# A change to a kernel

A Trainium2 kernel in raw Bass. Each change is traced through the code before it is run; then its result is given, and at the end why.

## The inputs

From the reference program:

~~~python
kernel_name = 'mk_gnn_resnorm_d2_gnn_r8_6564ee'
_drawn_inputs = setup_inputs
def setup_inputs(seed: int=0):
    np.random.seed(seed)
    _w = jnp.asarray
    def _rec_inputs():
        import jax
        import jax.numpy as jnp
        _gk = jax.random.key(seed)
        x = -0.000202 + 1 * jax.random.normal(jax.random.fold_in(_gk, 1), (12500, 256), jnp.float32)
        src = jax.random.randint(jax.random.fold_in(_gk, 2), (200000,), 0, 12500, jnp.int32)
        dst = jax.random.randint(jax.random.fold_in(_gk, 3), (200000,), 0, 12500, jnp.int32)
        _o = jnp.argsort(dst, stable=True)
        src = src[_o]
        dst = dst[_o]
        return (x, src, dst)
    x, src, dst = _rec_inputs()
    def _L0_gnn_setup():
        import jax, jax.numpy as jnp
        import numpy as np
        N_NODES = 3125
        N_EDGES = 50000
        D = 256
        key = jax.random.key(seed)
        k1, k2, k3, k4, k5 = jax.random.split(key, 5)
        feat = jax.random.normal(k1, (N_NODES, D), dtype=jnp.float32)
        src = jax.random.randint(k2, (N_EDGES,), 0, N_NODES, dtype=jnp.int32)
        dst = jax.random.randint(k3, (N_EDGES,), 0, N_NODES, dtype=jnp.int32)
        a = float(np.sqrt(6.0 / (D + D)))
        W1 = jax.random.uniform(k4, (D, D), minval=-a, maxval=a, dtype=jnp.float32)
        W2 = jax.random.uniform(k5, (D, D), minval=-a, maxval=a, dtype=jnp.float32)
        b = jnp.zeros((D,), dtype=jnp.float32)
        return {'feat': feat, 'W1': W1, 'W2': W2, 'b': b, 'src': src, 'dst': dst}
    _L0_gnn_all = _L0_gnn_setup()
    _L0_gnn_in = {k: v for k, v in _L0_gnn_all.items() if k in ('W1', 'W2', 'b')}
    del _L0_gnn_all
    def _L1_gnn_setup():
        import jax, jax.numpy as jnp
        import numpy as np
        N_NODES = 12500
        N_EDGES = 200000
        IN_DIM = 256
        OUT_DIM = 256
        key = jax.random.key(seed)
        k1, k2, k3 = jax.random.split(key, 3)
        x = jax.random.normal(k1, (N_NODES, IN_DIM), dtype=jnp.float32)
        limit = 0.1 * np.sqrt(6.0 / (IN_DIM + OUT_DIM))
        W = jax.random.uniform(k2, (OUT_DIM, IN_DIM), dtype=jnp.float32, minval=-limit, maxval=limit)
        b = jnp.zeros((OUT_DIM,), dtype=jnp.float32)
        edge_index = jax.random.randint(k3, (2, N_EDGES), 0, N_NODES, dtype=jnp.int64)
        return {'x': x, 'W': W, 'b': b, 'edge_index': edge_index}
    _L1_gnn_all = _L1_gnn_setup()
    _L1_gnn_in = {k: v for k, v in _L1_gnn_all.items() if k in ('W', 'b')}
    del _L1_gnn_all
    return {'x': x, 'src': src, 'dst': dst, 'L0_gnn_W1': _L0_gnn_in['W1'], 'L0_gnn_W2': _L0_gnn_in['W2'], 'L0_gnn_b': _L0_gnn_in['b'], 'L1_gnn_W': _L1_gnn_in['W'], 'L1_gnn_b': _L1_gnn_in['b']}
def setup_inputs(seed=0):
    import zlib
    import numpy as np
    out = dict(_drawn_inputs(seed))
    spreads = {'L0_gnn_b': (0.0, 0.8), 'L1_gnn_b': (0.0, 0.1)}
    factors = {'L0_gnn_W2': 3.893}
    for name, (base, spread) in spreads.items():
        noise = np.random.default_rng([zlib.crc32(name.encode()), seed]).standard_normal(out[name].shape)
        drawn = base * np.exp(spread * noise) if base else spread * noise
        out[name] = jnp.asarray(drawn.astype(out[name].dtype))
    for name, factor in factors.items():
        out[name] = (out[name] * factor).astype(out[name].dtype)
    return out
~~~

## The kernel

This version passes the check below. Parts that the changes do not touch are left out, as marked.

~~~python
import concourse.bass as bass
from concourse import mybir
from contextlib import ExitStack
F32, BF16, I32 = mybir.dt.float32, mybir.dt.bfloat16, mybir.dt.int32
ALU = mybir.AluOpType
ACT = mybir.ActivationFunctionType
AX = mybir.AxisListType
P = 128
D = 256
KF = D // P
NODES = 12500
EDGES = 200000
NW = -(-NODES // P)
NPAD = NW * P
LAST_ROWS = NODES - (NW - 1) * P
ROUNDS = NW // 2
U = 32
TILES = ROUNDS * U
GT = 8
GR = U // GT
GROUPS = TILES // GT
DW = D + 1
PITCH = 264
ACC_W = NW + 1
BLOCKS = -(-TILES // P)
FULL_TILES = EDGES // P
LAST_EDGES = EDGES - FULL_TILES * P
LAST_BLOCK_TILES = TILES - (BLOCKS - 1) * P
PAD_SRC = NPAD - 1
PAD_DST = NODES
HB = 16
SB = 7
STEP_BATCHES = 69
STEP_TILES = 480
SRC_BATCHES = (TILES - STEP_TILES) // HB
HI = NW
GPB = P // GT
LAST_K = 1
FIND_K = 0
FIND_U = 8
TURN_U = 24
LAST_TURN_U = 18
LAST_MIX_U = 20
ENDS = ROUNDS - 1
AHEAD = 3
HOTS = 4
SUMS = 4
QT = U // 4
FINAL = -(-EDGES // P) - (ROUNDS - 1) * U
X_CHUNKS = [(w, w + 7) for w in range(0, NW, 7)]
KEPT = 6
KEPT_ROUNDS = ROUNDS - 2
KEPT_TILES = KEPT * KEPT_ROUNDS
UNIT = 3
KEPT_UNITS = KEPT_TILES // UNIT
UNITS = U * PITCH // (UNIT * D)
X_EVERY = 4
BASES_AT = 78
NAT_AT = NW * D - 4 * BLOCKS * P
KE = KEPT * P
DUMP = NPAD
LOOP_FIRST, LOOP_END = 2, ROUNDS - 1
def gnn(nc, x, src, dst, w1, w2, b0, wl, b1, out):
    table = [nc.dram_tensor("scaled_x", (NPAD, D), F32, kind="Internal").ap(),
             nc.dram_tensor("x1", (NPAD, D), F32, kind="Internal").ap()]
    kept = nc.dram_tensor("kept_rows", (KEPT_ROUNDS, P, KEPT * D), F32, kind="Internal").ap()
    base_dram = nc.dram_tensor("group_bases", (BLOCKS * GPB,), I32, kind="Internal").ap()
    sums_dram = [nc.dram_tensor(f"sums{n}", (NPAD + P, DW), F32, kind="Internal").ap() for n in range(2)]
    with ExitStack() as ctx:
        def sb(name, shape, dt=F32):
            return ctx.enter_context(nc.sbuf_tensor(name, shape, dt))
        def sem(name):
            return ctx.enter_context(nc.semaphore(name))
        big = sb("big", [P, ACC_W * DW])
        acc = big[:, :].rearrange("p (w f) -> p w f", w=ACC_W)
        x_all = big[:, 0:NW * D].rearrange("p (w f) -> p w f", w=NW)
        ring = sb("ring", [P, U, PITCH])
# ... lines 78 to 130 left out
        b0_s = sb("b0_s", [P, D])
        b1_s = sb("b1_s", [P, D])
        x_t = [sb(f"x_t{n}", [P, D]) for n in range(2)]
        a_t = [sb(f"a_t{n}", [P, 2, KF, P]) for n in range(2)]
        out_t = [sb(f"out_t{n}", [P, D]) for n in range(2)]
# ... lines 136 to 138 left out
        x_now = [x_t[n][:, :] for n in range(2)]
        x_last = [sums_space[:, n * D:(n + 1) * D] for n in range(2)]
        mask_last = sb("mask_last", [P, 2])
        wl_s = [a_t[n][:, 0, :, :] for n in range(2)]
        e = [sb(f"e{n}", [P, D]) for n in range(2)]
        step_rows = [e[n][:, 0:HI] for n in range(2)]
        scal = sb("scal", [P, 8])
        pair = [scal[:, 2 * n:2 * n + 2] for n in range(4)]
        stats = sb("stats", [P, 2, 6])
        mv = sb("mv", [P, 2, 2])
        banks = ctx.enter_context(nc.psum_tensor("banks", [P, 8, 512], F32))
        def group_sum(buf):
            return banks[:, buf, 0:DW]
        hist = banks[:, 4, 0:HI]
        step_sums = banks[:, 3, 0:HI]
        turned = [banks[:, 4 + s, :] for s in range(2)]
        project = [banks[:, 6, s * D:(s + 1) * D] for s in range(2)]
        project_last = [banks[:, 0, s * D:(s + 1) * D] for s in range(2)]
        found = banks[:, 4:6, 0:UNIT * NW].rearrange("p b (t n) -> p b t n", t=UNIT)
        lane_row = banks[:, 7, 0:P]
        consts_made = sem("consts_made")
        edges_loaded = [sem(f"edges_loaded{n}") for n in range(2)]
        edges_padded = sem("edges_padded")
        weights_loaded = sem("weights_loaded")
# ... lines 163 to 215 left out
        stored = [sem(f"stored{n}") for n in range(2)]
# ... lines 217 to 221 left out
        projected = sem("projected")
        square_ready = sem("square_ready")
# ... lines 224 to 239 left out
        def group_no(layer, i, k):
            return layer * GROUPS + i * GR + k
        def node_no(layer, m):
            return layer * ROUNDS + m
        @block.sync
        def _(sp):
# ... lines 246 to 259 left out
            def load_x_chunk(first, end):
                if end * D > NAT_AT:
                    sp.wait_ge(x_padded, 1)
                whole = min(end, NW - 1)
                sp.dma_start(x_all[:, first:whole, :],
                             x[first * P:whole * P, :].rearrange("(w p) f -> p w f", p=P)).then_inc(x_loaded, 16)
                if end == NW:
                    sp.dma_start(x_all[0:LAST_ROWS, NW - 1, :], x[(NW - 1) * P:NODES, :]).then_inc(x_loaded, 16)
            def load_weights():
                sp.dma_start(w1_s[:, :, :], w1.rearrange("(k p) n -> p k n", p=P)).then_inc(weights_loaded, 16)
                sp.dma_start(w2_s[:, :, :], w2.rearrange("(k p) n -> p k n", p=P)).then_inc(weights_loaded, 16)
                sp.dma_start(wl_s[0].rearrange("p a b -> p (a b)"), wl[0:P, :]).then_inc(weights_loaded, 16)
                sp.dma_start(wl_s[1].rearrange("p a b -> p (a b)"), wl[P:D, :]).then_inc(weights_loaded, 16)
                sp.dma_start(b0_s[:, :], b0.rearrange("(a n) -> a n", a=1).to_broadcast([P, D])).then_inc(weights_loaded, 16)
                sp.dma_start(b1_s[:, :], b1.rearrange("(a n) -> a n", a=1).to_broadcast([P, D])).then_inc(weights_loaded, 16)
            def pass_bases():
                sp.wait_ge(bases_made, 1)
                sp.dma_start(base_dram.rearrange("(b j) -> b j", b=BLOCKS), gmin_i[:, :]).then_inc(bases_stored, 16)
                sp.wait_ge(bases_stored, 16)
                sp.dma_start(base_row[:, :], base_dram.rearrange("(a n) -> a n", a=1)).then_inc(bases_loaded, 16)
            def store_kept(n):
                place, half = n % UNITS, n % (KEPT // UNIT)
                sp.wait_ge(early_in[place], 16 * UNIT * (n // UNITS + 1))
                sp.dma_start(kept[n * UNIT // KEPT, :, half * UNIT * D:(half + 1) * UNIT * D],
                             early[place]).then_inc(kept_out[place], 16)
# ... lines 285 to 292 left out
            def load_x(layer, m, w, s):
                if layer == 1:
                    rows = table[1][bass.ds(w * P, P), :]
                    sp.dma_start(x_t[s][:, :], rows).then_inc(x_in[s], 16)
                elif isinstance(w, int) and w == NW - 1:
                    sp.dma_start(x_t[s][0:LAST_ROWS, :], x[w * P:NODES, :]).then_inc(x_in[s], 16)
                else:
                    sp.dma_start(x_t[s][:, :], x[bass.ds(w * P, P), :]).then_inc(x_in[s], 16)
            def store(layer, m, w, s):
                sp.wait_ge(out_ready[s], node_no(layer, m) + 1)
                if layer == 0:
                    sp.dma_start(table[1][bass.ds(w * P, P), :], out_t[s][:, :]).then_inc(stored[s], 16)
                elif isinstance(w, int) and w == NW - 1:
                    sp.dma_start(out[w * P:NODES, :], out_t[s][0:LAST_ROWS, :]).then_inc(stored[s], 16)
                else:
                    sp.dma_start(out[bass.ds(w * P, P), :], out_t[s][:, :]).then_inc(stored[s], 16)
            def load_x_last(layer):
                first = (NW - 2) * P
                rows = table[1] if layer else x
                for n in range(2):
                    sp.wait_ge(x_in[n], 16 * (node_no(layer, ENDS - 1) + 1))
                sp.dma_start(x_last[0], rows[first:first + P, :]).then_inc(x_in[0], 16)
                sp.dma_start(x_last[1][0:LAST_ROWS, :], rows[first + P:NODES, :]).then_inc(x_in[1], 16)
            def next_pair(layer, m, last=False):
                sp.wait_ge(var_ready, node_no(layer, m) + 1)
                for s in range(0 if last else 2):
                    load_x(layer, m + 1, 2 * m + 2 + s, s)
                for s in range(2):
                    store(layer, m, 2 * m + s, s)
            def layer_end(layer):
                for s in range(2):
                    sp.wait_ge(stored[s], 16 * ((layer + 1) * ROUNDS + 1))
                if layer == 0:
                    sp.sem_inc(table1_whole, 1)
            def sum_rows(layer, s, w):
                sp.dma_start(sums_t[:, s, :], sums_dram[layer][bass.ds(w * P, P), :]).then_inc(sums_in, 16)
            def load_kept(i):
                sp.wait_ge(groups_done, group_no(0, i - 1, 0) + 1)
                sp.dma_start(ring[:, 0:KEPT, 0:D], kept[bass.ds(i - 1, 1), :, :].rearrange(
                    "a p (t f) -> p (a t) f", t=KEPT)).then_inc(kept_in, 16)
            def load_places(i):
                if not (isinstance(i, int) and i == 1):
                    sp.wait_ge(places_made, i - 1)
                sp.dma_start(place_src[:, :], src[bass.ds(i * U * P, KE)].rearrange("(a n) -> a n", a=1)
                             .to_broadcast([P, KE])).then_inc(places_in, 16)
            def middle_round(layer, i, kept_ahead=False, places_ahead=False):
                if kept_ahead:
                    load_kept(i + 1)
                if places_ahead:
                    load_places(i + 2)
                next_pair(layer, i - 1)
            sp.wait_ge(flag_made, 1)
            disordered = sp.value_load(flag[0:1, 0:1], min_val=0, max_val=1)
            with sp.If(disordered == 0):
# ... lines 347 to 349 left out
                for layer in range(2):
# ... lines 351 to 360 left out
                        middle_round(layer, i, layer == 0, layer == 0)
                    middle_round(layer, KEPT_ROUNDS - 1, layer == 0)
                    middle_round(layer, KEPT_ROUNDS)
                    load_x_last(layer)
                    next_pair(layer, ROUNDS - 2, last=True)
                    for s in range(2):
                        store(layer, ROUNDS - 1, NW - 2 + s, s)
                    layer_end(layer)
            with sp.Else():
                sp.wait_ge(acc_zeroed, 1)
                for n in range(2):
                    sp.dma_start(sums_dram[n][0:NPAD, :].rearrange("(p w) f -> p (w f)", p=P),
                                 big[:, 0:NW * DW]).then_inc(sums_zeroed, 16)
# ... lines 374 to 391 left out
        def _(g):
# ... lines 393 to 417 left out
            def gather_quarter(layer, i, q, end=U, first=0):
                g.wait_ge(idx_ready, (layer * ROUNDS + i) * 4 + q + 1)
                g.sem_inc(gather_turn, 1)
                for u in range(max(q * QT, first), min((q + 1) * QT, end)):
                    g.indirect_dma_start(ring[:, u, 0:D], None, table[layer],
                                         bass.IndirectOffsetOnAxis(ap=idx[:, u:u + 1], axis=0)).then_inc(rows_in[u], 16)
            def gather_kept(n):
                place, t = n // UNIT % UNITS, n % UNIT
                if t == 0 and n >= UNITS * UNIT:
                    g.wait_ge(kept_out[place], 16 * (n // (UNITS * UNIT)))
                tile = (n // KEPT + 1) * U + n % KEPT
                sources = first_src[:, n:n + 1] if n < KEPT else src_col[:, tile:tile + 1]
                g.indirect_dma_start(early[place][:, t * D:(t + 1) * D], None, x,
                                     bass.IndirectOffsetOnAxis(ap=sources, axis=0)).then_inc(early_in[place], 16)
            g.wait_ge(first_in, 16)
            for n in range(KEPT):
# ... lines 434 to 475 left out
        def _(act):
# ... lines 477 to 484 left out
            def step_batch(n, half, tiles=SB):
                act.wait_ge(steps_used, n + 1)
                act.sem_inc(act_turn, 1)
                for t in range(tiles):
                    for digit, (first, size) in enumerate(((0, P), (P, HI))):
                        last = nc.scalar.activation(steps[:, half, t, first:first + size], columns[:, 0:size], ACT.Sign,
                                                    bias=step_digits[:, digit, bass.ds(n * SB + t, 1)], scale=-1.0)
                last.then_inc(steps_made, 1)
# ... lines 493 to 510 left out
            act.wait_ge(w_turned, 1)
            nc.scalar.copy(wt_s[:, :, :], banks[:, 0, :].rearrange("p (k o) -> p k o", k=KF)).then_inc(w_copied, 1)
            for c, (first, end) in enumerate(X_CHUNKS):
                if c % 2 == 1:
# ... lines 515 to 518 left out
            def refill(layer, i, q):
                act.wait_ge(groups_done, group_no(layer, i, q) + 1)
                act.sem_inc(act_turn, 1)
                nc.scalar.copy(idx[:, q * QT:(q + 1) * QT],
                               src_col[:, bass.ds(i * U + U + q * QT, QT)]).then_inc(idx_ready, 1)
            def clear_sums(m):
                act.wait_ge(mixed, 2 * m + 2)
                act.sem_inc(act_turn, 1)
                nc.scalar.copy(acc[:, bass.ds(2 * m, 2), :],
                               zeros[:, :].unsqueeze(1).to_broadcast([P, 2, DW])).then_inc(acc_zeroed, 1)
            def take_sums(m, sums):
                act.sem_inc(act_turn, 1)
                nc.scalar.copy(halves[:, :, 0, :], sums[:, :, 0:D]).then_inc(sums_taken, 1)
            def take_turned(layer, m):
                parts = 2 if layer == 0 else 1
                for s in range(2):
                    act.wait_ge(halves_turned, 2 * node_no(layer, m) + s + 1)
                    if s == 0:
                        act.wait_ge(projected, 2 * node_no(layer, m) + 2)
                    act.sem_inc(act_turn, 1)
                    nc.scalar.copy(a_t[s][:, 0:parts, :, :].rearrange("p h k n -> p (h k n)"),
                                   turned[s][:, 0:parts * D]).then_inc(a_ready[s], 1)
            def roots(layer, m):
                if layer == 0:
                    act.wait_ge(square_ready, m + 1)
                    nc.scalar.activation(pair[2], pair[1], ACT.Sqrt).then_inc(norm_ready, 1)
                act.wait_ge(var_ready, node_no(layer, m) + 1)
                nc.scalar.activation(pair[3], mv[:, :, 1], ACT.Sqrt, bias=epsilon[:, 0:1]).then_inc(var_rooted, 1)
            def scale_kept(i):
                act.wait_ge(kept_in, 16 * i)
                act.sem_inc(act_turn, 1)
                act.wait_ge(r_kept_made, i)
                act.sem_inc(act_turn, 1)
                for u in range(KEPT):
                    last = nc.scalar.activation(ring[:, u, 0:D], ring[:, u, 0:D], ACT.Copy,
                                                scale=r_kept[:, bass.ds(i * KEPT + u, 1)])
                last.then_inc(kept_scaled, 1)
            def round_(layer, i, sums, ended, with_kept=False, last=False):
                if with_kept:
                    scale_kept(i)
                for q in range(4):
                    if sums and q == LAST_K + 1:
                        if layer == 0 and not last:
                            clear_sums(i - 1)
                        elif layer == 1:
                            act.wait_ge(groups_added, group_no(layer, i, LAST_K + 1) + SUMS)
                            take_sums(i - 1, acc[:, bass.ds(2 * i - 2, 2), :])
                    if sums and q == (LAST_K + 1 if last else GR - 1):
                        take_turned(layer, i - 1)
                    refill(layer, i, q)
                    if ended and q == 0:
                        roots(layer, i - 2)
            act.wait_ge(flag_made, 1)
            disordered = act.value_load(flag[0:1, 0:1], min_val=0, max_val=1)
            with act.If(disordered == 0):
                for c in range(len(X_CHUNKS)):
                    act.wait_ge(table_stored[c], 16)
                for layer in range(2):
# ... lines 577 to 581 left out
                        round_(layer, i, True, True, layer == 0)
                    round_(layer, ROUNDS - 1, True, True, last=True)
                    if layer == 1:
                        act.wait_ge(groups_added, 2 * GROUPS + SUMS)
                        take_sums(ENDS, acc[:, NW - 2:NW, :])
                    take_turned(layer, ENDS)
                    roots(layer, ENDS - 1)
                    if layer == 0:
                        for m in range(ENDS - 1, ROUNDS):
                            clear_sums(m)
                    roots(layer, ENDS)
            with act.Else():
                for layer in range(2):
                    with act.Fori(0, TILES) as t:
                        act.wait_ge(tile_over, layer * TILES + t + 1)
                        act.sem_inc(act_turn, 1)
                        nc.scalar.copy(idx[:, 0:1], src_col[:, bass.ds(t, 1)]).then_inc(one_idx_ready, 1)
                    with act.Fori(0, ROUNDS) as m:
                        if layer == 1:
                            act.wait_ge(sums_in, 32 * (node_no(layer, m) + 1))
                            take_sums(m, sums_t)
                        take_turned(layer, m)
                        roots(layer, m)
        @block.vector
        def _(v):
            def ordered():
                v.drain()
            def hot_batch(n, batch, half):
                v.wait_ge(hot_used, n + 1)
                for digit, hots, size in ((src_lo, lo_hot, P), (src_hi, hi_hot, HI)):
                    vals = digit[:, bass.ds(batch * HB, HB)]
                    last = nc.vector.tensor_tensor(hots[half], lane_row[:, 0:size].unsqueeze(1).to_broadcast([P, HB, size]),
                                                   vals.unsqueeze(2).to_broadcast([P, HB, size]), ALU.is_equal)
                last.then_inc(hot_made, 1)
# ... lines 616 to 624 left out
            nc.vector.tensor_reduce(bounds[:, 0, :], by_tile, AX.X, ALU.min)
            nc.vector.tensor_reduce(bounds[:, 1, :], by_tile, AX.X, ALU.max).then_inc(bounds_made, 1)
            v.wait_ge(edges_in_cols, 1)
            nc.vector.tensor_scalar(digit_t, src_col[:, 0:TILES], P - 1, None, ALU.bitwise_and)
# ... lines 629 to 660 left out
            nc.vector.tensor_tensor(step_rows[1][:, 0:1], step_sums[:, 0:1], step_rows[0][:, HI - 1:HI],
                                    ALU.add).then_inc(step_diffs_made, 1)
            v.wait_ge(counts_whole, 1)
            nc.vector.tensor_scalar(r[:, :], hist, 1.0, None, ALU.max).then_inc(degree_ready, 1)
            v.wait_ge(degree_rooted, 1)
            nc.vector.reciprocal(r[:, :], root[:, :]).then_inc(r_made, 1)
# ... lines 667 to 688 left out
            v.wait_ge(bad_summed, 1)
            nc.vector.tensor_scalar(flag[:, :], banks[0:1, 2, 0:1], 0.0, None, ALU.is_gt).then_inc(flag_made, 1)
            v.wait_ge(bases_loaded, 16)
            nc.vector.tensor_scalar(block_row[:, :], base_row[:, :], P - 1, None, ALU.bitwise_and)
# ... lines 693 to 708 left out
            def group_hot(first_tile, buf):
                rel = dst_rel[:, bass.ds(first_tile, GT)].unsqueeze(2).to_broadcast([P, GT, P])
                nc.vector.tensor_tensor(dst_hot[:, buf, :, :],
                                        lane_row.unsqueeze(1).to_broadcast([P, GT, P]),
                                        rel, ALU.is_equal).then_inc(dst_hot_made, 1)
            def make_places(i):
                v.wait_ge(places_in, 16 * i)
                nc.vector.tensor_scalar(place_src[:, :], place_src[:, :], P - 1, None, ALU.bitwise_and)
                ordered()
                nc.vector.tensor_scalar(place_hot[:, :], place_src[:, :], lane[:, 0:1], None,
                                        ALU.is_equal).then_inc(places_made, 1)
                shape = [P, 2, UNIT, NW]
                blocks = src_hi[:, bass.ds(i * U, KEPT)].rearrange("p (b t) -> p b t", b=2)
                nc.vector.tensor_tensor(block_hot, lane_row[:, 0:NW].unsqueeze(1).unsqueeze(1).to_broadcast(shape),
                                        blocks.unsqueeze(3).to_broadcast(shape), ALU.is_equal)
                ordered()
            def find_r(i):
                v.wait_ge(places_found, i)
                nc.vector.tensor_tensor(found, found, block_hot, ALU.mult)
                ordered()
                nc.vector.tensor_reduce(r_kept[:, bass.ds(i * KEPT, KEPT)].rearrange("p (b t) -> p b t", b=2), found, AX.X,
                                        ALU.add).then_inc(r_kept_made, 1)
            nc.vector.memset(big[:, NW * D:ACC_W * DW], 0.0)
            for c, (first, end) in enumerate(X_CHUNKS):
# ... lines 733 to 737 left out
            for place in range(UNITS):
                v.wait_ge(kept_out[place], 16 * len(range(place, KEPT_UNITS, UNITS)))
            nc.vector.memset(ring[:, :, D:DW], 1.0).then_inc(ring_ones, 1)
            def load_block(i, k):
                return v.value_load(block_row[0:1, bass.ds(i * GR + k, 1)], min_val=0, max_val=NW - 1)
            def add_group(layer, i, k, block):
                v.wait_ge(groups_done, group_no(layer, i, k) + 1)
                for n in range(2):
                    here = big[:, bass.ds((block + n) * DW, DW)]
                    last = nc.vector.scalar_tensor_tensor(here, group_sum(k % SUMS), here_mask[:, n, bass.ds(i * GR + k, 1)],
                                                          here, ALU.mult, ALU.add)
                last.then_inc(groups_added, 1)
            def mix(m, sums, xs=x_now, mask=pair[0], last=False):
                two = bass.ds(2 * m, 2)
                nc.vector.scalar_tensor_tensor(mask, sums[:, :, D], 0.0, r[:, two], ALU.is_gt, ALU.mult)
                if last:
                    v.wait_ge(halves_turned, 2 * m)
                for s in range(2):
                    v.wait_ge(x_in[s], 16 * (m + 1))
                    nc.vector.scalar_tensor_tensor(halves[:, s, 0, :], xs[s], root[:, bass.ds(2 * m + s, 1)],
                                                   sums[:, s, 0:D], ALU.mult, ALU.add)
                    nc.vector.tensor_tensor(halves[:, s, 1, :], xs[s], sums[:, s, 0:D],
                                            ALU.mult).then_inc(mixed, 1)
                ordered()
            def finish_sums(layer, m, sums, xs=x_now, mask=scal, results=project):
                for s in range(2):
                    v.wait_ge(stored[s], 16 * (node_no(layer, m) + 1))
                if layer == 0:
                    v.wait_ge(projected, 2 * m + 4)
                    for s in range(2):
                        nc.vector.scalar_tensor_tensor(e[s][:, :], results[s], mask[:, s:s + 1], b0_s[:, :],
                                                       ALU.mult, ALU.add)
                    ordered()
                    for s in range(2):
                        nc.vector.scalar_tensor_tensor(e[s][:, :], e[s][:, :], 0.01, e[s][:, :], ALU.mult, ALU.max)
                    ordered()
                    for s in range(2):
                        nc.vector.tensor_tensor_reduce(out=out_t[s][:, :], in0=e[s][:, :], in1=e[s][:, :], scale=1.0,
                                                       scalar=0.0, op0=ALU.mult, op1=ALU.add,
                                                       accum_out=scal[:, 2 + s:3 + s])
                    ordered()
                    v.sem_inc(square_ready, 1)
                else:
                    nc.vector.tensor_scalar(pair[0], sums[:, :, D], 1.0, None, ALU.add)
                    ordered()
                    nc.vector.reciprocal(pair[1], pair[0])
                    ordered()
                    nc.vector.tensor_tensor(pair[2], pair[1], sums[:, :, D], ALU.mult)
                    ordered()
                    for s in range(2):
                        v.wait_ge(x_in[s], 16 * (node_no(1, m) + 1))
                        nc.vector.scalar_tensor_tensor(e[s][:, :], b1_s[:, :], scal[:, 4 + s:5 + s], xs[s],
                                                       ALU.mult, ALU.add)
                    ordered()
                    v.wait_ge(projected, NW + 2 * m + 4)
                    for s in range(2):
                        nc.vector.scalar_tensor_tensor(out_t[s][:, :], results[s], scal[:, 2 + s:3 + s], e[s][:, :],
                                                       ALU.mult, ALU.add)
                    ordered()
            def moments(layer, m, xs=x_now):
                if layer == 0:
                    v.wait_ge(norm_ready, m + 1)
                    nc.vector.tensor_scalar(pair[2], pair[2], 1e-12, None, ALU.max)
                    ordered()
                    nc.vector.reciprocal(pair[0], pair[2])
                    ordered()
                    for s in range(2):
                        nc.vector.scalar_tensor_tensor(out_t[s][:, :], e[s][:, :], scal[:, s:s + 1], xs[s],
                                                       ALU.mult, ALU.add)
                    ordered()
                for s in range(2):
                    nc.vector.bn_stats(stats[:, s, :], out_t[s][:, :])
                ordered()
                for s in range(2):
                    nc.vector.bn_aggr(mv[:, s, :], stats[:, s, :])
                ordered()
                v.sem_inc(var_ready, 1)
            def norm(layer, m):
                v.wait_ge(var_rooted, node_no(layer, m) + 1)
                nc.vector.reciprocal(pair[3], pair[3])
                ordered()
                for s in range(2):
                    nc.vector.tensor_scalar(out_t[s][:, :], out_t[s][:, :], mv[:, s, 0:1], scal[:, 6 + s:7 + s],
                                            ALU.subtract, ALU.mult).then_inc(out_ready[s], 1)
                ordered()
            def round_(layer, i, sums, ended, find=False, last=False):
                block = load_block(i, 0)
                for k in range(GR):
                    first_tile = i * U + (k + AHEAD) * GT
                    if not last or k == 0:
                        group_hot(first_tile, (k + AHEAD) % HOTS)
                    if find and k == FIND_K:
                        make_places(i + 1)
                    if find and k == FIND_K + 1:
                        find_r(i + 1)
                    add_group(layer, i, k, block)
                    if k < GR - 1:
                        block = load_block(i, k + 1)
                    ordered()
                    if ended and k == 0:
                        finish_sums(layer, i - 2, acc[:, bass.ds(2 * i - 4, 2), :])
                        moments(layer, i - 2)
                    if ended and k == LAST_K:
                        norm(layer, i - 2)
                    if sums and k == LAST_K and layer == 0:
                        mix(i - 1, acc[:, bass.ds(2 * i - 2, 2), :])
            v.wait_ge(w_copied, 1)
            v.wait_ge(weights_loaded, 96)
            v.wait_ge(flag_made, 1)
            disordered = v.value_load(flag[0:1, 0:1], min_val=0, max_val=1)
            with v.If(disordered == 0):
                v.wait_ge(acc_zeroed_act, 1)
                ordered()
                for layer in range(2):
                    if layer == 1:
                        v.wait_ge(acc_zeroed, ROUNDS)
                    round_(layer, 0, False, False, layer == 0)
                    round_(layer, 1, True, False, layer == 0)
                    with v.Fori(2, KEPT_ROUNDS) as i:
                        round_(layer, i, True, True, layer == 0)
                    round_(layer, KEPT_ROUNDS, True, True)
                    round_(layer, ROUNDS - 1, True, True, last=True)
                    if layer == 0:
                        mix(ENDS, acc[:, NW - 2:NW, :], x_last, mask_last[:, :], last=True)
                    finish_sums(layer, ENDS - 1, acc[:, NW - 4:NW - 2, :])
                    moments(layer, ENDS - 1)
                    norm(layer, ENDS - 1)
                    finish_sums(layer, ENDS, acc[:, NW - 2:NW, :], x_last, mask_last, project_last)
                    moments(layer, ENDS, x_last)
                    norm(layer, ENDS)
                    if layer == 0:
                        for k in range(1, GR):
                            group_hot(TILES + (k - 1) * GT, (k + AHEAD) % HOTS)
            with v.Else():
                v.wait_ge(acc_zeroed_act, 1)
                ordered()
                v.sem_inc(acc_zeroed, 1)
                for layer in range(2):
                    with v.Fori(0, TILES) as t:
                        n = layer * TILES + t
                        v.wait_ge(tile_over, n + 1)
                        nc.vector.tensor_copy(scal[:, 5:6], dst_col[:, bass.ds(t, 1)]).then_inc(dcol_ready, 1)
                        ordered()
                        v.wait_ge(drow_spread, n + 1)
# ... lines 882 to 898 left out
                    with v.Fori(0, ROUNDS) as m:
                        v.wait_ge(sums_in, 32 * (node_no(layer, m) + 1))
                        if layer == 0:
                            mix(m, sums_t)
# ... lines 903 to 911 left out
            def turn_edges(n):
                pe.wait_ge(edges_float, n + 1)
                for b in range(BLOCKS):
                    rows = P if b < BLOCKS - 1 else LAST_BLOCK_TILES
                    last = nc.tensor.transpose(banks[:, 4 * n + b // 4, (b % 4) * P:(b % 4) * P + rows],
                                               nat[n][0:rows, b * P:(b + 1) * P], ident[0:rows, 0:rows])
                last.then_inc(edges_turned, 1)
            def hist_batch(n, half, first, last_one):
                pe.wait_ge(hot_made, n + 1)
                for t in range(HB):
                    last = nc.tensor.matmul(hist, lo_hot[half][:, t, :], hi_hot[half][:, t, :],
                                            start=first and t == 0, stop=last_one and t == HB - 1)
                last.then_inc(hot_used, 1)
            def step_batch(n, half, first, last_one, tiles=SB):
                pe.wait_ge(steps_made, n + 1)
                for t in range(tiles):
                    last = nc.tensor.matmul(step_sums, steps[:, half, t, 0:P], steps[:, half, t, P:P + HI],
                                            start=first and t == 0, stop=last_one and t == tiles - 1)
                last.then_inc(steps_used, 1)
# ... lines 931 to 938 left out
            def span(n, first):
                for half in range(2):
                    hist_batch(2 * n + half, half, first and half == 0, False)
                    step_batch(2 * n + half, half, first and half == 0, False)
# ... lines 943 to 960 left out
            def turn_halves(layer, m):
                for s in range(2):
                    if layer == 0:
                        pe.wait_ge(mixed, 2 * m + s + 1)
                    elif s == 0:
                        pe.wait_ge(sums_taken, m + 1)
                    for h in range(2 if layer == 0 else 1):
                        for k in range(KF):
                            place = (h * KF + k) * P
                            last = nc.tensor.transpose(turned[s][:, place:place + P], halves[:, s, h, k * P:(k + 1) * P],
                                                       ident[:, :])
                    last.then_inc(halves_turned, 1)
            def products(layer, m, results=project):
                weights = (w1_s, w2_s) if layer == 0 else (wt_s,)
                for s in range(2):
                    pe.wait_ge(a_ready[s], node_no(layer, m) + 1)
                    parts = [(a_t[s][:, h, k, :], w[:, k, :]) for h, w in enumerate(weights) for k in range(KF)]
                    for n, (left, right) in enumerate(parts):
                        last = nc.tensor.matmul(results[s], left, right, start=n == 0, stop=n == len(parts) - 1)
                    last.then_inc(projected, 1)
            def find_places(i):
                pe.wait_ge(places_made, i)
                for t in range(KEPT):
                    last = nc.tensor.matmul(found[:, t // UNIT, t % UNIT, :], place_hot[:, t * P:(t + 1) * P], r[:, :],
                                            start=True, stop=True)
                last.then_inc(places_found, 1)
            def round_(layer, i, finish, end=U, with_kept=False, find=False, last_one=False):
                for k in range(GR):
                    pe.wait_ge(dst_hot_made, group_no(layer, i, k) + 1)
                    pe.wait_ge(groups_added, group_no(layer, i, k) + 1)
                    tiles = range(k * GT, min((k + 1) * GT, end))
                    for u in tiles:
                        if with_kept and u < KEPT:
                            pe.wait_ge(kept_scaled, i)
                        elif u < KEPT:
                            rounds_before = (layer * 2 + i) if layer else (0 if isinstance(i, int) and i == 0 else 1)
                            pe.wait_ge(rows_in[u], 16 * (rounds_before + 1))
                        else:
                            rounds_before = layer * (ROUNDS if u < FINAL else ROUNDS - 1) + i
                            pe.wait_ge(rows_in[u], 16 * (rounds_before + 1))
                        last = nc.tensor.matmul(group_sum(k % SUMS), dst_hot[:, k % HOTS, u - k * GT, :], ring[:, u, 0:DW],
                                                start=u == tiles[0], stop=u == tiles[-1])
                        if u == tiles[-1]:
                            last.then_inc(groups_done, 1)
                        if find and u == FIND_U - 1:
                            find_places(i + 1)
                        if finish and u == (LAST_TURN_U if last_one else TURN_U) - 1:
                            if find:
                                pe.wait_ge(r_kept_made, i + 1)
                            turn_halves(layer, i - 1)
                        if finish and u == (LAST_MIX_U if last_one else U) - 1:
                            products(layer, i - 1)
# ... lines 1013 to 1042 left out
def same(ring):
    return ring[:, 2, 0:P]
_INS = ["x", "src", "dst", "L0_gnn_W1", "L0_gnn_W2", "L0_gnn_b", "L1_gnn_W", "L1_gnn_b"]
def kernel(**inputs):
# ... lines 1047 to 1052 left out
    for name in _INS:
        a = np.ascontiguousarray(inputs[name])
        arrays[f"in_{name}"] = a
        args.append(nc.dram_tensor(f"in_{name}", a.shape, mb.dt.from_np(a.dtype), kind="ExternalInput").ap())
    result = nc.dram_tensor("result", (NODES, D), mb.dt.float32, kind="ExternalOutput").ap()
# ... lines 1058 to 1061 left out
~~~

## The check

Each version is built for the chip and then run in the instruction-level simulator with its race detector on. The run must end, and the outputs must be finite and agree with the reference within bounds. A version can fail by a data race, a semaphore race, a deadlock, NaN or inf, wrong values, a read of memory that it has not written, or a refusal by the build. The simulator fills memory that was never written with NaN and refuses most reads of bytes that still belong to an earlier tile.

## Change 1, to the kernel above

~~~diff
--- before.py
+++ after.py
@@ -142,6 +142,10 @@
         wl_s = [a_t[n][:, 0, :, :] for n in range(2)]
         e = [sb(f"e{n}", [P, D]) for n in range(2)]
         step_rows = [e[n][:, 0:HI] for n in range(2)]
+        e_now = [e[n][:, :] for n in range(2)]
+        out_now = [out_t[n][:, :] for n in range(2)]
+        e_last = [ring[:, FINAL + n, 0:D] for n in range(2)]
+        out_last = [ring[:, FINAL + 2 + n, 0:D] for n in range(2)]
         scal = sb("scal", [P, 8])
         pair = [scal[:, 2 * n:2 * n + 2] for n in range(4)]
         stats = sb("stats", [P, 2, 6])
@@ -298,14 +302,14 @@
                     sp.dma_start(x_t[s][0:LAST_ROWS, :], x[w * P:NODES, :]).then_inc(x_in[s], 16)
                 else:
                     sp.dma_start(x_t[s][:, :], x[bass.ds(w * P, P), :]).then_inc(x_in[s], 16)
-            def store(layer, m, w, s):
+            def store(layer, m, w, s, rows=out_now):
                 sp.wait_ge(out_ready[s], node_no(layer, m) + 1)
                 if layer == 0:
-                    sp.dma_start(table[1][bass.ds(w * P, P), :], out_t[s][:, :]).then_inc(stored[s], 16)
+                    sp.dma_start(table[1][bass.ds(w * P, P), :], rows[s]).then_inc(stored[s], 16)
                 elif isinstance(w, int) and w == NW - 1:
-                    sp.dma_start(out[w * P:NODES, :], out_t[s][0:LAST_ROWS, :]).then_inc(stored[s], 16)
+                    sp.dma_start(out[w * P:NODES, :], rows[s][0:LAST_ROWS, :]).then_inc(stored[s], 16)
                 else:
-                    sp.dma_start(out[bass.ds(w * P, P), :], out_t[s][:, :]).then_inc(stored[s], 16)
+                    sp.dma_start(out[bass.ds(w * P, P), :], rows[s]).then_inc(stored[s], 16)
             def load_x_last(layer):
                 first = (NW - 2) * P
                 rows = table[1] if layer else x
@@ -364,7 +368,7 @@
                     load_x_last(layer)
                     next_pair(layer, ROUNDS - 2, last=True)
                     for s in range(2):
-                        store(layer, ROUNDS - 1, NW - 2 + s, s)
+                        store(layer, ROUNDS - 1, NW - 2 + s, s, out_last)
                     layer_end(layer)
             with sp.Else():
                 sp.wait_ge(acc_zeroed, 1)
@@ -565,6 +569,8 @@
                             take_sums(i - 1, acc[:, bass.ds(2 * i - 2, 2), :])
                     if sums and q == (LAST_K + 1 if last else GR - 1):
                         take_turned(layer, i - 1)
+                        if last and layer == 1:
+                            roots(layer, i - 1)
                     refill(layer, i, q)
                     if ended and q == 0:
                         roots(layer, i - 2)
@@ -585,8 +591,8 @@
                         act.wait_ge(groups_added, 2 * GROUPS + SUMS)
                         take_sums(ENDS, acc[:, NW - 2:NW, :])
                     take_turned(layer, ENDS)
-                    roots(layer, ENDS - 1)
                     if layer == 0:
+                        roots(layer, ENDS - 1)
                         for m in range(ENDS - 1, ROUNDS):
                             clear_sums(m)
                     roots(layer, ENDS)
@@ -759,13 +765,26 @@
                     nc.vector.tensor_tensor(halves[:, s, 1, :], xs[s], sums[:, s, 0:D],
                                             ALU.mult).then_inc(mixed, 1)
                 ordered()
-            def finish_sums(layer, m, sums, xs=x_now, mask=scal, results=project):
+            def first_end(m):
                 for s in range(2):
-                    v.wait_ge(stored[s], 16 * (node_no(layer, m) + 1))
+                    v.wait_ge(projected, 2 * m + 3 + s)
+                    nc.vector.scalar_tensor_tensor(e_last[s], project_last[s], mask_last[:, s:s + 1], b0_s[:, :],
+                                                   ALU.mult, ALU.add)
+                    ordered()
+                    nc.vector.scalar_tensor_tensor(e_last[s], e_last[s], 0.01, e_last[s], ALU.mult, ALU.max)
+                    ordered()
+                    nc.vector.tensor_tensor_reduce(out=out_last[s], in0=e_last[s], in1=e_last[s], scale=1.0,
+                                                   scalar=0.0, op0=ALU.mult, op1=ALU.add, accum_out=scal[:, 2 + s:3 + s])
+                ordered()
+                v.sem_inc(square_ready, 1)
+            def finish_sums(layer, m, sums, xs=x_now, results=project, es=e_now, outs=out_now):
+                if outs is out_now:
+                    for s in range(2):
+                        v.wait_ge(stored[s], 16 * (node_no(layer, m) + 1))
                 if layer == 0:
                     v.wait_ge(projected, 2 * m + 4)
                     for s in range(2):
-                        nc.vector.scalar_tensor_tensor(e[s][:, :], results[s], mask[:, s:s + 1], b0_s[:, :],
+                        nc.vector.scalar_tensor_tensor(e[s][:, :], results[s], scal[:, s:s + 1], b0_s[:, :],
                                                        ALU.mult, ALU.add)
                     ordered()
                     for s in range(2):
@@ -786,15 +805,15 @@
                     ordered()
                     for s in range(2):
                         v.wait_ge(x_in[s], 16 * (node_no(1, m) + 1))
-                        nc.vector.scalar_tensor_tensor(e[s][:, :], b1_s[:, :], scal[:, 4 + s:5 + s], xs[s],
+                        nc.vector.scalar_tensor_tensor(es[s], b1_s[:, :], scal[:, 4 + s:5 + s], xs[s],
                                                        ALU.mult, ALU.add)
                     ordered()
                     v.wait_ge(projected, NW + 2 * m + 4)
                     for s in range(2):
-                        nc.vector.scalar_tensor_tensor(out_t[s][:, :], results[s], scal[:, 2 + s:3 + s], e[s][:, :],
+                        nc.vector.scalar_tensor_tensor(outs[s], results[s], scal[:, 2 + s:3 + s], es[s],
                                                        ALU.mult, ALU.add)
                     ordered()
-            def moments(layer, m, xs=x_now):
+            def moments(layer, m, xs=x_now, es=e_now, outs=out_now):
                 if layer == 0:
                     v.wait_ge(norm_ready, m + 1)
                     nc.vector.tensor_scalar(pair[2], pair[2], 1e-12, None, ALU.max)
@@ -802,22 +821,22 @@
                     nc.vector.reciprocal(pair[0], pair[2])
                     ordered()
                     for s in range(2):
-                        nc.vector.scalar_tensor_tensor(out_t[s][:, :], e[s][:, :], scal[:, s:s + 1], xs[s],
+                        nc.vector.scalar_tensor_tensor(outs[s], es[s], scal[:, s:s + 1], xs[s],
                                                        ALU.mult, ALU.add)
                     ordered()
                 for s in range(2):
-                    nc.vector.bn_stats(stats[:, s, :], out_t[s][:, :])
+                    nc.vector.bn_stats(stats[:, s, :], outs[s])
                 ordered()
                 for s in range(2):
                     nc.vector.bn_aggr(mv[:, s, :], stats[:, s, :])
                 ordered()
                 v.sem_inc(var_ready, 1)
-            def norm(layer, m):
+            def norm(layer, m, outs=out_now):
                 v.wait_ge(var_rooted, node_no(layer, m) + 1)
                 nc.vector.reciprocal(pair[3], pair[3])
                 ordered()
                 for s in range(2):
-                    nc.vector.tensor_scalar(out_t[s][:, :], out_t[s][:, :], mv[:, s, 0:1], scal[:, 6 + s:7 + s],
+                    nc.vector.tensor_scalar(outs[s], outs[s], mv[:, s, 0:1], scal[:, 6 + s:7 + s],
                                             ALU.subtract, ALU.mult).then_inc(out_ready[s], 1)
                 ordered()
             def round_(layer, i, sums, ended, find=False, last=False):
@@ -830,6 +849,10 @@
                         make_places(i + 1)
                     if find and k == FIND_K + 1:
                         find_r(i + 1)
+                    if last and layer == 1 and k == LAST_K + 1:
+                        finish_sums(layer, i - 1, acc[:, NW - 4:NW - 2, :])
+                        moments(layer, i - 1)
+                        norm(layer, i - 1)
                     add_group(layer, i, k, block)
                     if k < GR - 1:
                         block = load_block(i, k + 1)
@@ -837,10 +860,12 @@
                     if ended and k == 0:
                         finish_sums(layer, i - 2, acc[:, bass.ds(2 * i - 4, 2), :])
                         moments(layer, i - 2)
-                    if ended and k == LAST_K:
+                    if ended and k == LAST_K and not (last and layer == 0):
                         norm(layer, i - 2)
                     if sums and k == LAST_K and layer == 0:
                         mix(i - 1, acc[:, bass.ds(2 * i - 2, 2), :])
+                    if ended and k == LAST_K and last and layer == 0:
+                        norm(layer, i - 2)
             v.wait_ge(w_copied, 1)
             v.wait_ge(weights_loaded, 96)
             v.wait_ge(flag_made, 1)
@@ -859,12 +884,14 @@
                     round_(layer, ROUNDS - 1, True, True, last=True)
                     if layer == 0:
                         mix(ENDS, acc[:, NW - 2:NW, :], x_last, mask_last[:, :], last=True)
-                    finish_sums(layer, ENDS - 1, acc[:, NW - 4:NW - 2, :])
-                    moments(layer, ENDS - 1)
-                    norm(layer, ENDS - 1)
-                    finish_sums(layer, ENDS, acc[:, NW - 2:NW, :], x_last, mask_last, project_last)
-                    moments(layer, ENDS, x_last)
-                    norm(layer, ENDS)
+                        finish_sums(layer, ENDS - 1, acc[:, NW - 4:NW - 2, :])
+                        moments(layer, ENDS - 1)
+                        norm(layer, ENDS - 1)
+                        first_end(ENDS)
+                    else:
+                        finish_sums(layer, ENDS, acc[:, NW - 2:NW, :], x_last, project_last, e_last, out_last)
+                    moments(layer, ENDS, x_last, e_last, out_last)
+                    norm(layer, ENDS, out_last)
                     if layer == 0:
                         for k in range(1, GR):
                             group_hot(TILES + (k - 1) * GT, (k + AHEAD) % HOTS)
~~~

### Trace

1. The diff, hunk by hunk.
 - New views: `e_now`, `out_now`; `e_last` is ring slots FINAL, FINAL+1 and `out_last` is FINAL+2, FINAL+3.
 - `store` takes `rows`; the last store of each layer reads `out_last`.
 - ACT: `roots(1, 47)` moves into the last round, after `take_turned`; layer 0 keeps its place.
 - Vector: new `first_end`; `finish_sums` loses `mask`, gains `es`/`outs`, and skips `stored` for `out_last`.
 - `moments` and `norm` take `es`/`outs`.
 - Last round: layer 1 finishes node 47 before `add_group` k=2; layer 0 runs `mix(47)` before `norm(46)`.
 - The tail uses `first_end(48)` in layer 0 and `finish_sums` on `e_last`/`out_last` in layer 1.

2. Numbers. NW=98, ROUNDS=49, ENDS=48, GROUPS=196, and FINAL=1563-48*32=27. So `e_last` is slots 27, 28 and `out_last` is slots 29, 30, all below U=32. Only columns 0:256 are touched, so the ones in column 256 survive.

3. Does anything else use slots 27 to 30 in round 48? PE's `rounds_before = layer * (ROUNDS if u < FINAL else ROUNDS - 1) + i` counts only 48 gathers per layer for u>=27, so the last round leaves them alone. The gather calls are left out. PE's round-47 reads precede round 48's `groups_done`, on which Vector waits in `add_group`. Layer 1's gathers read `table[1]`, whose completion is announced by `table1_whole` after `layer_end` waits for every store; the gather's own wait is left out. The last store follows `norm(48)`, hence every use of `e_last`. Closed on the printed lines.

4. Is the dropped `stored` wait needed? Offsets imply an initial 16: `layer_end(0)` waits 16*50=800, one initial credit plus 49 stores. The skipped wait protected `out_t`; node 48 now uses ring slots. Stores 47 and 48 may be in flight together on `stored[s]`, but the next waits on it ask for 800 (`layer_end` and layer 1's `finish_sums(1,0)`), the full total. Layer 1 ends at 16*99. No partial value is relied on. `out_ready` may run from 48 to 49 before SP reads it, but one Vector queue supplies both in order.

5. Does `mix(47)` before `norm(46)` deadlock or clobber? It waits `x_in[s] >= 16*48`; `next_pair(0,46)` issues those loads after `var_ready >= 47`, before its stores, and `moments(46)` ran at k=0. It writes `pair[0]`, while `norm` uses `pair[3]`, `mv` and `out_t`. PE finished reading the old halves in round 47 before its k=3 `groups_done`. ACT gives `roots(46)` after q=0. Closed.

6. Layer 1, round 48, k=2: can Vector hang in `finish_sums(1,47)`?
 - `stored` 16*97 needs node 46's stores, enabled by `norm(46)` at k=1.
 - `x_in` 16*97 is loaded by `next_pair(1,46)`.
 - `projected` 98+94+4=196 equals initial 2+98+96, that is `products(1,47)` at u=19.
 - PE's group k=2 needs `groups_added >= 391` and `dst_hot_made >= 391`, both met without Vector's k=2 add: the hot group was made three groups ahead.
 - `turn_halves` needs `sums_taken` 48; ACT takes sums once `groups_added` reaches 390+4=394, which k=1's add supplies.
 - ACT copies the turned halves before the moved `roots(1,47)`, so PE gets `a_ready`.
 - `roots` needs `var_ready` 97 from `moments`; `norm` then gets `var_rooted` 97. Its `refill` comes after, and round 48's indices were refilled in round 47.
 No cycle. Blocks 94 and 95 are the ones ACT also takes after k=1.

7. Small state in the tail. `pair[1]` is rewritten by `first_end` only after `moments(47)` saw `norm_ready`, so ACT has read it. `mv` and `pair[3]` are reused after `norm(47)` saw `var_rooted`. `mask_last` is written by `mix(48)`, which ends with `ordered()`. In layer 0 `finish_sums(47)` now reads `scal[:, 0:2]`, still node 47's mask, as `mix(48)` writes `mask_last`. Whether the left-out Else path passes the old `mask` argument is not visible.

8. Now `first_end` and PSUM. It executes `v.wait_ge(projected, 2 * m + 3 + s)`: for m=48, 99 with s=0 and 100 with s=1. The count is right: initial 2, 96 from products 0 to 47, then 99 after the first half, 100 after the second. The removed path waited for 100 before reading either half.
 Both halves are `banks[:, 0, s * D:(s + 1) * D]`, columns 0:256 and 256:512 of bank 0: 1 KiB each, one 2 KiB bank, all four quadrants. With s=0, Vector reads bank 0 knowing only that the first half is complete; PE's second half may be writing columns 256:512 of the same bank. The Trainium skill's PSUM page says a TensorE write and a VectorE read of one bank and quadrant collide even on disjoint columns, and that guarding must be by bank.

9. Does some other edge order PE's s=1 matmuls before that read? PE for s=1 waits only `a_ready[1]`. Vector reaches `first_end` after `norm(47)`, whose `var_rooted` comes from ACT after `take_turned(0,48)`. That proves `a_ready[1]` was raised, not that the matmuls consuming it ended. `finish_sums(0,47)` waits `projected >= 98`, which is `products(47)`. Nothing PE signals after its second half reaches Vector before the wait for 100, which comes after the s=0 read. In time PE probably ends early, since Vector first runs node 47's finish, moments and norm; but that is elapsed time, not an order. The `products(…, project_last)` call itself is left out, though the printed view and counts fix its bank and increments.
 Elsewhere a half is read early only with separate banks: `turned[s]` is bank 4+s, while `project`, shared in bank 6, is read after both increments. Unclosed.

10. Layer 1's tail waits `projected` 98+96+4=198, both halves, so bank 0 is safe there. Layer 1's group 0 writes bank 0 after `rows_in` for table 1, following the final store. Operands are legal: one PSUM input each, fp32, ring rows unit-stride.

11. Weighing. Ring aliasing, store counters and the moved layer-1 finish all close. One unordered pair remains: in layer 0, Vector's read of `project_last[0]` against PE's writes of `project_last[1]` in bank 0, because 99 replaces 100. Its bytes are disjoint and elapsed time favours PE, so a checker that looks only at overlapping bytes or at actual overlap would pass it. A checker ordering by bank reports it. The forecast is a PSUM bank conflict, category B.

Verdict before the run: it fails with a data race (chance of passing: 33 in 100).

### Result

The version failed with a data race.

~~~text
PsumBankConflict: PSUM bank conflict (core 0): DVE READ(banks) and the earlier PE WRITE(banks) both use PSUM bank 0, partitions 0-31, and nothing orders them: the earlier instruction is PE instruction #4232 and engine DVE is only synchronized with PE instructions through #4228.
Prior Instruction I-6275 :  PE Matmult out=[dt.float32@banks_set+256:[[4096, 128], [1, 256]]] in=[dt.float32@w2_s_set+256:[[512, 128], [1, 256]], dt.float32@a_t1_set+384:[[512, 128], [1, 128]]] start_tensor_calc=False stop_tensor_calc=True tile_size=(128, 128) tile_position=(0, 0)  update:S[projected]++1
Current Instruction I-4547 : DVE TensorScalarPtr wait:S[projected]>=99 out=[dt.float32@ring_set+7128:[[8448, 128], [1, 256]]] in=[dt.float32@banks_set:[[4096, 128], [1, 256]], dt.float32@mask_last_set:[[2, 128], [1, 1]], dt.float32@b0_s_set:[[256, 128], [1, 256]]] op0=AluOpType.mult reverse0=False op1=AluOpType.add reverse1=False apply_transpose=False is_tensor_scalar_addr=False is_scalar_tensor_tensor=True is_tensor_tensor_scan=False negate_second_output=False 
~~~

## Trying a fix

Step 8 found it: the DVE instruction waiting `projected>=99` reads `banks` columns 0:256 into `e_last[0]`, while PE #4232 writes `banks+256`, also bank 0, from `a_t1` and `w2_s`. DVE is ordered only through #4228, the matmul that ends the first half. Both halves must be counted before either read.

~~~diff
--- before.py
+++ after.py
@@ -767,6 +767,6 @@
                 ordered()
             def first_end(m):
+                v.wait_ge(projected, 2 * m + 4)
                 for s in range(2):
-                    v.wait_ge(projected, 2 * m + 3 + s)
                     nc.vector.scalar_tensor_tensor(e_last[s], project_last[s], mask_last[:, s:s + 1], b0_s[:, :],
                                                    ALU.mult, ALU.add)
~~~

For m=48 the wait is now 100, the count after both halves of bank 0, so both `e_last` reads follow every PE write there. PE's second half needs only `a_ready[1]`, raised before ACT's `roots(0, 47)`, so no cycle arises. The remaining risk is a second fault that this one hid: ring slots 27 to 30 against left-out gathers, the moved layer 1 finish, or the left-out Else calls. Chance of passing: 80 in 100.

The patched version passed the check.

The pass confirms that a wait for 100 before both reads cures the conflict; the patched version was not run on a chip. It gives up the per-half wait, the overlap of the first half's read with the second half's matmuls. "Both halves must be counted" holds only while `project_last` keeps both in bank 0, the other place to mend. "every PE write there" is too wide: layer 1 writes bank 0 later.

## Why change 1 failed

The deciding rule, from the message and the Trainium skill's page on PSUM, is that two engines must be ordered per bank and quadrant, even for disjoint columns. Before the change, one wait for both increments of `projected` stood ahead of both reads.

On a chip, simultaneous access would raise `PSUM_COLLISION` and corrupt the read. Whether they meet is not run: ACT raises `a_ready[1]` before `roots(47)`, so Vector finishes node 47 after that, and PE has likely finished.

The trace in hindsight. The forecast was right, for the real cause. Steps 8 and 9 decided it, and both hold.

Recounted: FINAL 27, so slot 27 starts at 27*264=7128, matching `ring_set+7128`; `projected` 98, 99, 100, 196 and 198; `groups_added` 394; `stored` 800.

The result settles step 11's doubt: the checker orders by bank and needs no overlapping bytes. The pass of the patched version also settles, for this check, the Else path's build in step 7 and the ring slots in step 3. Steps 3, 4, 7, 9 and 10 rested partly on left-out lines, so "Closed on the printed lines" in step 3 claimed too much: the gather calls and the gather's wait for `table1_whole` are not printed. "PE probably ends early" in step 9 was a guess.

To carry over. When one wait for a whole PSUM result is split into a wait per half, check that the halves lie in different banks or in different 32-partition quadrants: disjoint columns of one bank and quadrant do not let another engine read one half while TensorE may still write the other.
